# A change to a kernel

A Trainium2 kernel in Tile for eight cores. Each change is traced through the code before it is run; then its result is given, and at the end why.

## The inputs

From the reference program:

~~~python
kernel_name = 'mk_sandwich_d1_jaxref_r8_ac9704'
~~~

The reference program's inputs, by name, type and shape, before any split over the cores:

~~~text
L0_attn_x: bfloat16 [16, 512, 128]
L0_attn_Wq: bfloat16 [128, 512]
L0_attn_Wk: bfloat16 [128, 512]
L0_attn_Wv: bfloat16 [128, 512]
L0_attn_Wo: bfloat16 [512, 128]
L0_ffn_w1_w: bfloat16 [512, 128]
L0_ffn_w1_s: bfloat16 [512]
L0_ffn_w2_w: bfloat16 [512, 128]
L0_ffn_w2_s: bfloat16 [512]
L0_ffn_h1_w: bfloat16 [512, 512]
L0_ffn_h1_s: bfloat16 [512]
L0_ffn_h2_w: bfloat16 [512, 512]
L0_ffn_h2_s: bfloat16 [512]
L0_ffn_w3_w: bfloat16 [128, 512]
L0_ffn_w3_s: bfloat16 [128]
~~~

## The kernel

This version passes the check below.

~~~python
import numpy as np
import ml_dtypes
import concourse.bass as bass
import concourse.tile as tile
from concourse import mybir
BF = mybir.dt.bfloat16
F = mybir.dt.float32
AF = mybir.ActivationFunctionType
OP = mybir.AluOpType
GAMMA = 0.99
EPS = 1e-5
ACT_P = (
    (("As", 0), ("Ms", 0), ("A2", 0)),
    (("As", 0), ("Ms", 0), ("A2", 0), ("Ms", 1)),
)
NB = 2
T = 512
def input_shard_spec():
    return {"L0_attn_x": (("core_a", "core_b", "hbm"), None, None)}
def _tables():
    p = np.arange(128)
    j = np.arange(4)
    eps2 = EPS * GAMMA ** (-2.0 * (4 * p[:, None] + j[None, :]))
    ginv = GAMMA ** (-1.0 * (p[:, None] + 128 * j[None, :]))
    gt = np.broadcast_to(GAMMA ** np.arange(T)[None, :], (128, T))
    return np.ascontiguousarray(np.concatenate([eps2, ginv, gt], axis=1).astype(np.float32))
def kernel(tc, ins, outs):
    nc = tc.nc
    out = outs[0]
    x = ins["L0_attn_x"]
    tab_d = nc.inline_tensor(_tables(), name="ktab")
    from contextlib import ExitStack
    with ExitStack() as es:
        cp = es.enter_context(tc.sbuf_pool(name="const", bufs=1))
        wp = es.enter_context(tc.sbuf_pool(name="work", bufs=2))
        pp = es.enter_context(tc.psum_pool(name="pp", bufs=2))
        def sc_pair():
            return pp.tile([128, 1024], F, name="sc")
        def gn_bank(dt=F):
            return pp.tile([128, 512 if dt == F else 1024], dt, name="gn" if dt == F else "gnb", tag="gn", bufs=4)
        xn = cp.tile([128, NB, 4, 128], BF, name="xn")
        tab = cp.tile([128, 8 + T], F, name="tab")
        wqkv = cp.tile([128, 3, 512], BF, name="wqkv")
        Wo = cp.tile([128, 4, 128], BF, name="Wo")
        nc.sync.dma_start(out=xn[:, 0], in_=x[0].rearrange("(p j) d -> p j d", j=4))
        nc.scalar.dma_start(out=wqkv[:, 0], in_=ins["L0_attn_Wq"][:, :])
        nc.sync.dma_start(out=wqkv[:, 1], in_=ins["L0_attn_Wk"][:, :])
        nc.sync.dma_start(out=wqkv[:, 2], in_=ins["L0_attn_Wv"][:, :])
        nc.sync.dma_start(out=tab[:], in_=tab_d[:])
        nc.sync.dma_start(out=xn[:, 1], in_=x[1].rearrange("(p j) d -> p j d", j=4))
        raw = {}
        raw_h = cp.tile([128, 2, 4, 512], BF, name="raw_h", tag="every0")
        for n, ko, ki in (("w1", 4, 1), ("w2", 4, 1), ("h1", 4, 4), ("h2", 4, 4), ("w3", 1, 4)):
            w = raw_h[:, int(n[1]) - 1] if n in ("h1", "h2") else cp.tile([128, ko, ki * 128], BF, name="raw_" + n)[:]
            nc.sync.dma_start(out=w, in_=ins[f"L0_ffn_{n}_w"].rearrange("(k p) i -> p k i", p=128))
            sv = cp.tile([128, ko], BF, name="s_" + n)
            nc.sync.dma_start(out=sv[:], in_=ins[f"L0_ffn_{n}_s"].rearrange("(k p) -> p k", p=128))
            raw[n] = (w, sv, ko, ki)
        nc.sync.dma_start(out=Wo[:], in_=ins["L0_attn_Wo"].rearrange("(g p) d -> p g d", p=128))
        eps2 = tab[:, 0:4]
        ginv = tab[:, 4:8]
        gt = tab[:, 8:8 + T]
        eps1 = cp.tile([128, 4], F, name="eps1")
        nc.vector.memset(eps1[:], EPS)
        mhalf = cp.tile([128, 4], F, name="mhalf")
        nc.vector.memset(mhalf[:], -0.5)
        warm = cp.tile([128, 4], F, name="warm")
        nc.gpsimd.tensor_tensor(warm[:], eps1[:], mhalf[:], op=OP.pow)
        ident = cp.tile([128, 128], BF, name="ident")
        m_le = cp.tile([128, 128], BF, name="m_le")
        m_lt = cp.tile([128, 128], BF, name="m_lt")
        m_bd = cp.tile([128, 128], BF, name="m_bd")
        for m in (ident, m_le, m_lt, m_bd):
            nc.vector.memset(m[:], 1.0)
        tri = dict(pattern=[[1, 128]], fill=0.0, base=0, channel_multiplier=-1)
        nc.gpsimd.affine_select(ident[:], ident[:], compare_op=OP.is_equal, **tri)
        nc.gpsimd.affine_select(m_le[:], m_le[:], compare_op=OP.is_ge, **tri)
        nc.gpsimd.affine_select(m_lt[:], m_lt[:], compare_op=OP.is_gt, **tri)
        bd3 = m_bd[:].rearrange("p (b r) -> p b r", r=32)
        nc.gpsimd.affine_select(bd3, bd3, pattern=[[-32, 4], [0, 32]], compare_op=OP.is_ge, fill=0.0, base=0, channel_multiplier=1)
        nc.gpsimd.affine_select(bd3, bd3, pattern=[[32, 4], [0, 32]], compare_op=OP.is_ge, fill=0.0, base=31, channel_multiplier=-1)
        wT = {}
        def prep_scale(n, k0, k1):
            w, sv, ko, ki = raw[n]
            for k in range(k0, k1):
                if ki * ko > 4:
                    nc.vector.tensor_scalar(w[:, k], w[:, k], sv[:, k:k + 1], None, op0=OP.mult)
                else:
                    nc.gpsimd.tensor_tensor(w[:, k], w[:, k], sv[:, k:k + 1].broadcast_to([128, ki * 128]), op=OP.mult)
        def prep_tr(n, i0, per, eng):
            w, sv, ko, ki = raw[n]
            if n not in wT:
                wT[n] = cp.tile([128, ki, ko * 128], BF, name="T_" + n)
            ps = gn_bank(BF)
            for i in range(i0, i0 + per):
                for k in range(ko):
                    c = ((i - i0) * ko + k) * 128
                    nc.tensor.transpose(ps[:, c:c + 128], w[:, k, i * 128:(i + 1) * 128], ident[:])
            dst = wT[n][:, i0:i0 + per].rearrange("p a b -> p (a b)")
            if eng:
                nc.vector.tensor_copy(dst, ps[:, 0:512])
            else:
                nc.scalar.copy(dst, ps[:, 0:512])
        def all_prep():
            prep_scale("w1", 0, 4)
            prep_scale("w2", 0, 4)
            yield
            prep_tr("w1", 0, 1, 1)
            prep_scale("w3", 0, 1)
            yield
            prep_tr("w2", 0, 1, 0)
            prep_scale("h1", 0, 2)
            yield
            prep_tr("w3", 0, 4, 1)
            prep_scale("h1", 2, 4)
            yield
            for i in range(4):
                prep_tr("h1", i, 1, i % 2)
                prep_scale("h2", i, i + 1)
                yield
            for i in range(4):
                prep_tr("h2", i, 1, i % 2)
                yield
        def rstd_of(mv, eps_ap, name):
            r = wp.tile([128, 4], F, name=name)
            ea = eps1[:] if eps_ap is None else eps_ap
            nc.gpsimd.tensor_tensor(r[:], mv[:, :, 1], ea, op=OP.add)
            nc.gpsimd.tensor_tensor(r[:], r[:], mhalf[:], op=OP.pow)
            return r
        def stats(src4, name):
            st = wp.tile([128, 4, 6], F, name=name + "_st")
            mv = wp.tile([128, 4, 2], F, name=name + "_mv")
            for j in range(4):
                nc.vector.bn_stats(st[:, j], src4[:, j])
                nc.vector.bn_aggr(mv[:, j], st[:, j])
            return mv
        def norm_steps(src4, name, dst_view):
            mv = stats(src4, name)
            r = rstd_of(mv, None, name + "_r")
            yield
            xh = wp.tile([128, 4, 128], BF, name=name + "_xh")
            for j in range(4):
                nc.vector.tensor_scalar(xh[:, j], src4[:, j], mv[:, j, 0:1], r[:, j:j + 1], op0=OP.subtract, op1=OP.mult)
            ps = gn_bank(BF)
            for j in range(4):
                nc.tensor.transpose(ps[:, j * 128:(j + 1) * 128], xh[:, j], ident[:])
            yield
            nc.vector.tensor_copy(dst_view, ps[:, 0:512].rearrange("d (j p) -> d j p", j=4))
            yield
        class Unit:
            def __init__(self, b, g, xT, oT):
                self.b, self.g, self.xT, self.oT = b, g, xT, oT
                self.acts = ACT_P[(b * 4 + g) % len(ACT_P)]
            def pT(self):
                gc = slice(self.g * 128, (self.g + 1) * 128)
                out = []
                for w in range(2):
                    ps = gn_bank()
                    nc.tensor.matmul(ps[:], wqkv[:, w, gc], self.xT[:], start=True, stop=True)
                    t = wp.tile([128, T], BF, name="qkT"[w] + "T", bufs=3)
                    nc.scalar.copy(t[:], ps[:])
                    out.append(t)
                self.qT, self.kT = out
            def pN(self):
                gc = slice(self.g * 128, (self.g + 1) * 128)
                gb = ginv.unsqueeze(2).broadcast_to([128, 4, 128])
                out = []
                for w in (1, 2, 0):
                    ps = gn_bank()
                    for i in range(4):
                        nc.tensor.matmul(ps[:, i * 128:(i + 1) * 128], self.xT[:, i * 128:(i + 1) * 128], wqkv[:, w, gc], start=True, stop=True, skip_group_check=True)
                    t = wp.tile([128, 4, 128], BF, name="qkv"[w] + "n", bufs=3)
                    pv = ps[:].rearrange("p (i d) -> p i d", i=4)
                    if w == 2:
                        nc.vector.tensor_tensor(t[:], pv, gb, op=OP.mult)
                    else:
                        nc.scalar.copy(t[:], pv)
                    if w == 1:
                        self.kw = wp.tile([128, 4, 128], BF, name="kw", bufs=3)
                        nc.gpsimd.tensor_tensor(self.kw[:], t[:], gb, op=OP.mult)
                    out.append(t)
                self.kn, self.vn, self.qn = out
            def state(self, lh, rh, name):
                ps = gn_bank()
                for i in range(3):
                    for n in range(i, 3):
                        nc.tensor.matmul(ps[:, n * 128:(n + 1) * 128], lh[:, i], rh[:, i],
                                         start=(i == 0 and n == 0), stop=True, skip_group_check=True)
                t = wp.tile([128, 3, 128], BF, name=name)
                nc.vector.tensor_tensor(t[:], ps[:, 0:384].rearrange("p (n d) -> p n d", n=3),
                                        m_bd[:].unsqueeze(1).broadcast_to([128, 3, 128]), op=OP.mult)
                return t
            def scores(self, lT, rT, strict, nm, bufs):
                t = wp.tile([128, 4, 4, 128], BF, name=nm, bufs=bufs)
                for hp in range(2):
                    ps = sc_pair()
                    for i in range(4):
                        for h in (2 * hp, 2 * hp + 1):
                            c = (h % 2) * 512 + i * 128
                            nc.tensor.matmul(ps[:, c:c + 128],
                                             lT[32 * h:32 * h + 32, i * 128:(i + 1) * 128],
                                             rT[32 * h:32 * h + 32, i * 128:(i + 1) * 128],
                                             start=True, stop=True, skip_group_check=True)
                    bv = ps[:].rearrange("p (s t) -> p s t", t=128)
                    tv = t[:, 2 * hp:2 * hp + 2].rearrange("p h s t -> p (h s) t")
                    if (nm, hp) in self.acts:
                        nc.scalar.copy(tv, bv)
                        nc.gpsimd.affine_select(tv, tv, pattern=[[0, 8], [1, 128]],
                                                compare_op=OP.is_gt if strict else OP.is_ge,
                                                fill=0.0, base=0, channel_multiplier=-1)
                    else:
                        nc.vector.tensor_tensor(tv, bv, (m_lt if strict else m_le)[:].unsqueeze(1).broadcast_to([128, 8, 128]), op=OP.mult)
                return t
            def intra(self, bank, lh, mat):
                for i in range(4):
                    for h in range(4):
                        nc.tensor.matmul(bank[32 * h:32 * h + 32, i * 128:(i + 1) * 128], lh[:, i, h * 32:h * 32 + 32], mat[:, h, i],
                                         start=False, stop=True, skip_group_check=True)
            def inter(self, bank, S, R, first):
                for i in range(1, 4):
                    nc.tensor.matmul(bank[:, i * 128:(i + 1) * 128], S[:, i - 1], R[:, i * 128:(i + 1) * 128],
                                     start=(first and i == 1), stop=True, skip_group_check=True)
            def sA(self):
                self.As = self.scores(self.kT, self.qT, False, "As", 3)
            def sM(self):
                self.Ms = self.scores(self.qT, self.kT, True, "Ms", 2)
            def sA2(self):
                self.A2 = self.scores(self.qT, self.wT, False, "A2", 2)
            def sCS(self):
                self.Ss = self.state(self.kn, self.kw, "Ss")
                self.Cs = self.state(self.qn, self.vn, "Cs")
            def sG(self):
                self.Gs = self.state(self.kn, self.Yn, "Gs")
            def sw(self):
                wb = gn_bank()
                self.inter(wb, self.Ss, self.qT, True)
                self.intra(wb, self.kw, self.As)
                self.wT = wp.tile([128, T], BF, name="wT")
                nc.vector.tensor_tensor(self.wT[:], wb[:], gt, op=OP.mult)
            def sY(self):
                yb = gn_bank()
                for i in range(1, 4):
                    nc.tensor.matmul(yb[:, i * 128:(i + 1) * 128], self.kT[:, i * 128:(i + 1) * 128], self.Cs[:, i - 1],
                                     start=(i == 1), stop=True, skip_group_check=True)
                for i in range(4):
                    for h in range(4):
                        nc.tensor.matmul(yb[:, i * 128 + h * 32:i * 128 + h * 32 + 32], self.Ms[:, h, i], self.vn[:, i, h * 32:h * 32 + 32],
                                         start=False, stop=True, skip_group_check=True)
                self.Yn = wp.tile([128, 4, 128], BF, name="Yn")
                nc.scalar.mul(self.Yn[:].rearrange("p i d -> p (i d)"), yb[:], -1.0)
            def so(self):
                bank = gn_bank()
                self.inter(bank, self.Cs, self.wT, True)
                self.inter(bank, self.Gs, self.qT, False)
                self.intra(bank, self.Yn, self.As)
                self.intra(bank, self.vn, self.A2)
                nc.scalar.copy(self.oT[:, self.g], bank[:])
        def post_steps(b, oT, res):
            ps = gn_bank()
            for j in range(4):
                for g in range(4):
                    nc.tensor.matmul(ps[:, j * 128:(j + 1) * 128],
                                     oT[:, g].rearrange("p (t j) -> p j t", j=4)[:, j], Wo[:, g],
                                     start=(g == 0), stop=(g == 3))
            yield
            y4 = ps[:].rearrange("p (j d) -> p j d", j=4)
            mv = stats(y4, "ln2")
            r = rstd_of(mv, eps2, "ln2_r")
            yield
            yl = wp.tile([128, 4, 128], BF, name="yl")
            for j in range(4):
                nc.vector.tensor_scalar(yl[:, j], y4[:, j], mv[:, j, 0:1], r[:, j:j + 1], op0=OP.subtract, op1=OP.mult)
            x2 = wp.tile([128, 4, 128], F, name="x2")
            nc.vector.tensor_tensor(x2[:], yl[:], xn[:, b], op=OP.add)
            x2T = wp.tile([128, T], BF, name="x2T")
            yield
            yield from norm_steps(x2, "ln3", x2T[:].rearrange("d (j p) -> d j p", j=4))
            h0 = wp.tile([128, 4, T], BF, name="h0", bufs=1)
            for k in range(4):
                p1, p2 = gn_bank(), gn_bank()
                for nm, p in (("w1", p1), ("w2", p2)):
                    nc.tensor.matmul(p[:], wT[nm][:, 0, k * 128:(k + 1) * 128], x2T[:], start=True, stop=True)
                g = wp.tile([128, T], BF, name="silu")
                nc.scalar.activation(g[:], p1[:], AF.Silu)
                nc.vector.tensor_tensor(h0[:, k], p2[:], g[:], op=OP.mult)
                yield
            cur = h0
            for n in ("h1", "h2"):
                nx = wp.tile([128, 4, T], BF, name="act_" + n, bufs=1)
                for k in range(4):
                    p = gn_bank()
                    for i in range(4):
                        nc.tensor.matmul(p[:], wT[n][:, i, k * 128:(k + 1) * 128], cur[:, i], start=(i == 0), stop=(i == 3))
                    nc.scalar.activation(nx[:, k], p[:], AF.Gelu)
                    yield
                cur = nx
            ps = gn_bank()
            for j in range(4):
                for i in range(4):
                    nc.tensor.matmul(ps[:, j * 128:(j + 1) * 128], cur[:, i, j * 128:(j + 1) * 128], wT["w3"][:, i],
                                     start=(i == 0), stop=(i == 3))
            y4 = ps[:].rearrange("p (j d) -> p j d", j=4)
            mv = stats(y4, "ln4")
            r = rstd_of(mv, None, "ln4_r")
            yield
            yl = wp.tile([128, 4, 128], BF, name="yl4")
            for j in range(4):
                nc.vector.tensor_scalar(yl[:, j], y4[:, j], mv[:, j, 0:1], r[:, j:j + 1], op0=OP.subtract, op1=OP.mult)
            final = cp.tile([128, 4, 128], BF, name=f"final{b}")
            nc.vector.tensor_tensor(final[:], yl[:], x2[:], op=OP.add)
            res.append(final)
            yield
        every = [cp.tile([128, 8, 512], BF, name=f"every{b}", tag=f"every{b}") for b in range(NB)]
        def send(b, final):
            with tc.collective(replica_groups=[list(range(8))], shared_outs=[every[b][:]], sems=1) as cc:
                (recv,) = cc.sems
                cc.remote_dma_broadcast_einops(every[b][:], final[:].rearrange("p j d -> p (j d)"), remote_sem=recv, repeat="R p f -> S p R f")
                cc.wait_inc(recv, 16, acquire=[every[b][:]])
            ov = out.rearrange("(r b) (p j) d -> p r b (j d)", b=NB, j=4)
            for r in range(0, 8, 4):
                nc.sync.dma_start(out=ov[:, r:r + 4, b], in_=every[b][:, r:r + 4])
        xTs = [wp.tile([128, T], BF, name="xT") for _ in range(NB)]
        oTs = [wp.tile([128, 4, T], BF, name="oT") for _ in range(NB)]
        U = [Unit(b, g, xTs[b], oTs[b]) for b in range(NB) for g in range(4)]
        ln1 = [norm_steps(xn[:, b], "ln1", xTs[b][:].rearrange("d (p j) -> d j p", j=4)) for b in range(NB)]
        done = []
        prep = all_prep()
        post = post_steps(0, oTs[0], done)
        side = [None]
        per = (0, 2, 2, 2, 1, 1, 2, 2)
        def run_side(k):
            for _ in range(k):
                if side[0] is not None and next(side[0], "end") == "end":
                    side[0] = None
        ET = mybir.EngineType
        with tc.manual_schedule(engines={ET.PE, ET.Activation, ET.DVE, ET.Pool}):
            for _ in ln1[0]:
                pass
            U[0].pT()
            U[0].pN()
            next(ln1[1])
            U[0].sA()
            next(ln1[1])
            U[1].pT()
            U[0].sM()
            next(ln1[1])
            U[0].sCS()
            U[1].pN()
            for n in range(8):
                if n == 1:
                    side[0] = prep
                has1, has2 = n + 1 < 8, n + 2 < 8
                if has1:
                    U[n + 1].sA()
                U[n].sw()
                if n > 0:
                    U[n - 1].so()
                if n == 4:
                    side[0] = post
                run_side(per[n])
                if has1:
                    U[n + 1].sM()
                U[n].sY()
                if has1:
                    U[n + 1].sCS()
                run_side(per[n])
                U[n].sA2()
                if has2:
                    U[n + 2].pT()
                U[n].sG()
                if has2:
                    U[n + 2].pN()
                run_side(per[n])
            U[7].so()
            run_side(100)
        send(0, done[0])
        for _ in post_steps(1, oTs[1], done):
            pass
        send(1, done[1])
~~~

## The check

Each version is built for the chip and then run in the instruction-level simulator with its race detector on. The run must end, and the outputs must be finite and agree with the reference within bounds. A version can fail by a data race, a semaphore race, a deadlock, NaN or inf, wrong values, a read of memory that it has not written, or a refusal by the build. The simulator fills memory that was never written with NaN and refuses most reads of bytes that still belong to an earlier tile. Tile gives a tile its slot at its first write; tiles of one tag take their slots in the order in which the code first writes them, while other ready work may be reordered; a deadlock over slots is found when the kernel is built.

## Change 1, to the kernel above

~~~diff
--- before.py
+++ after.py
@@ -20,7 +20,7 @@
 def _tables():
     p = np.arange(128)
     j = np.arange(4)
-    eps2 = EPS * GAMMA ** (-2.0 * (4 * p[:, None] + j[None, :]))
+    eps2 = EPS * GAMMA ** (-2.0 * (2 * p[:, None] + 256 * (j // 2)[None, :] + (j % 2)[None, :]))
     ginv = GAMMA ** (-1.0 * (p[:, None] + 128 * j[None, :]))
     gt = np.broadcast_to(GAMMA ** np.arange(T)[None, :], (128, T))
     return np.ascontiguousarray(np.concatenate([eps2, ginv, gt], axis=1).astype(np.float32))
@@ -38,21 +38,21 @@
             return pp.tile([128, 1024], F, name="sc")
         def gn_bank(dt=F):
             return pp.tile([128, 512 if dt == F else 1024], dt, name="gn" if dt == F else "gnb", tag="gn", bufs=4)
-        xn = cp.tile([128, NB, 4, 128], BF, name="xn")
+        xn = cp.tile([128, NB, 2, 2, 128], BF, name="xn")
         tab = cp.tile([128, 8 + T], F, name="tab")
         wqkv = cp.tile([128, 3, 512], BF, name="wqkv")
         Wo = cp.tile([128, 4, 128], BF, name="Wo")
-        nc.sync.dma_start(out=xn[:, 0], in_=x[0].rearrange("(p j) d -> p j d", j=4))
+        xv = x.rearrange("b (h p j) d -> p b h j d", h=2, j=2)
+        nc.sync.dma_start(out=xn[:, 0], in_=xv[:, 0])
         nc.scalar.dma_start(out=wqkv[:, 0], in_=ins["L0_attn_Wq"][:, :])
         nc.sync.dma_start(out=wqkv[:, 1], in_=ins["L0_attn_Wk"][:, :])
         nc.sync.dma_start(out=wqkv[:, 2], in_=ins["L0_attn_Wv"][:, :])
         nc.sync.dma_start(out=tab[:], in_=tab_d[:])
-        nc.sync.dma_start(out=xn[:, 1], in_=x[1].rearrange("(p j) d -> p j d", j=4))
+        nc.sync.dma_start(out=xn[:, 1], in_=xv[:, 1])
         raw = {}
-        raw_h = cp.tile([128, 2, 4, 512], BF, name="raw_h", tag="every0")
         for n, ko, ki in (("w1", 4, 1), ("w2", 4, 1), ("h1", 4, 4), ("h2", 4, 4), ("w3", 1, 4)):
-            w = raw_h[:, int(n[1]) - 1] if n in ("h1", "h2") else cp.tile([128, ko, ki * 128], BF, name="raw_" + n)[:]
-            nc.sync.dma_start(out=w, in_=ins[f"L0_ffn_{n}_w"].rearrange("(k p) i -> p k i", p=128))
+            w = cp.tile([128, ko, ki * 128], BF, name="raw_" + n)
+            nc.sync.dma_start(out=w[:], in_=ins[f"L0_ffn_{n}_w"].rearrange("(k p) i -> p k i", p=128))
             sv = cp.tile([128, ko], BF, name="s_" + n)
             nc.sync.dma_start(out=sv[:], in_=ins[f"L0_ffn_{n}_s"].rearrange("(k p) -> p k", p=128))
             raw[n] = (w, sv, ko, ki)
@@ -66,6 +66,8 @@
         nc.vector.memset(mhalf[:], -0.5)
         warm = cp.tile([128, 4], F, name="warm")
         nc.gpsimd.tensor_tensor(warm[:], eps1[:], mhalf[:], op=OP.pow)
+        zero = cp.tile([128, 512], BF, name="zero")
+        nc.vector.memset(zero[:], 0.0)
         ident = cp.tile([128, 128], BF, name="ident")
         m_le = cp.tile([128, 128], BF, name="m_le")
         m_lt = cp.tile([128, 128], BF, name="m_lt")
@@ -73,12 +75,14 @@
         for m in (ident, m_le, m_lt, m_bd):
             nc.vector.memset(m[:], 1.0)
         tri = dict(pattern=[[1, 128]], fill=0.0, base=0, channel_multiplier=-1)
-        nc.gpsimd.affine_select(ident[:], ident[:], compare_op=OP.is_equal, **tri)
-        nc.gpsimd.affine_select(m_le[:], m_le[:], compare_op=OP.is_ge, **tri)
-        nc.gpsimd.affine_select(m_lt[:], m_lt[:], compare_op=OP.is_gt, **tri)
         bd3 = m_bd[:].rearrange("p (b r) -> p b r", r=32)
-        nc.gpsimd.affine_select(bd3, bd3, pattern=[[-32, 4], [0, 32]], compare_op=OP.is_ge, fill=0.0, base=0, channel_multiplier=1)
-        nc.gpsimd.affine_select(bd3, bd3, pattern=[[32, 4], [0, 32]], compare_op=OP.is_ge, fill=0.0, base=31, channel_multiplier=-1)
+        def build_ident():
+            nc.gpsimd.affine_select(ident[:], ident[:], compare_op=OP.is_equal, **tri)
+            nc.gpsimd.affine_select(m_le[:], m_le[:], compare_op=OP.is_ge, **tri)
+        def build_masks():
+            nc.gpsimd.affine_select(m_lt[:], m_lt[:], compare_op=OP.is_gt, **tri)
+            nc.gpsimd.affine_select(bd3, bd3, pattern=[[-32, 4], [0, 32]], compare_op=OP.is_ge, fill=0.0, base=0, channel_multiplier=1)
+            nc.gpsimd.affine_select(bd3, bd3, pattern=[[32, 4], [0, 32]], compare_op=OP.is_ge, fill=0.0, base=31, channel_multiplier=-1)
         wT = {}
         def prep_scale(n, k0, k1):
             w, sv, ko, ki = raw[n]
@@ -122,84 +126,104 @@
                 prep_tr("h2", i, 1, i % 2)
                 yield
         def rstd_of(mv, eps_ap, name):
-            r = wp.tile([128, 4], F, name=name)
-            ea = eps1[:] if eps_ap is None else eps_ap
-            nc.gpsimd.tensor_tensor(r[:], mv[:, :, 1], ea, op=OP.add)
-            nc.gpsimd.tensor_tensor(r[:], r[:], mhalf[:], op=OP.pow)
+            r = wp.tile([128, 2], F, name=name)
+            nc.gpsimd.tensor_tensor(r[:], mv[:, :, 1], eps_ap, op=OP.add)
+            nc.gpsimd.tensor_tensor(r[:], r[:], mhalf[:, 0:2], op=OP.pow)
             return r
-        def stats(src4, name):
-            st = wp.tile([128, 4, 6], F, name=name + "_st")
-            mv = wp.tile([128, 4, 2], F, name=name + "_mv")
-            for j in range(4):
-                nc.vector.bn_stats(st[:, j], src4[:, j])
+        def stats(src2, name):
+            st = wp.tile([128, 2, 6], F, name=name + "_st")
+            mv = wp.tile([128, 2, 2], F, name=name + "_mv")
+            for j in range(2):
+                nc.vector.bn_stats(st[:, j], src2[:, j])
+            for j in range(2):
                 nc.vector.bn_aggr(mv[:, j], st[:, j])
             return mv
-        def norm_steps(src4, name, dst_view):
-            mv = stats(src4, name)
-            r = rstd_of(mv, None, name + "_r")
-            yield
-            xh = wp.tile([128, 4, 128], BF, name=name + "_xh")
-            for j in range(4):
-                nc.vector.tensor_scalar(xh[:, j], src4[:, j], mv[:, j, 0:1], r[:, j:j + 1], op0=OP.subtract, op1=OP.mult)
+        def normed(dst, src2, mv, r):
+            for j in range(2):
+                nc.vector.tensor_scalar(dst[:, j], src2[:, j], mv[:, j, 0:1], r[:, j:j + 1], op0=OP.subtract, op1=OP.mult)
+        def norm_steps(src2, name, dst_view, gap):
+            mv = stats(src2, name)
+            r = rstd_of(mv, eps1[:, 0:2], name + "_r")
+            for _ in range(gap):
+                yield
+            xh = wp.tile([128, 2, 128], BF, name=name + "_xh")
+            normed(xh, src2, mv, r)
             ps = gn_bank(BF)
-            for j in range(4):
+            for j in range(2):
                 nc.tensor.transpose(ps[:, j * 128:(j + 1) * 128], xh[:, j], ident[:])
-            yield
-            nc.vector.tensor_copy(dst_view, ps[:, 0:512].rearrange("d (j p) -> d j p", j=4))
-            yield
+            if gap:
+                yield
+            nc.vector.tensor_copy(dst_view, ps[:, 0:256].rearrange("d (j p) -> d j p", j=2))
         class Unit:
-            def __init__(self, b, g, xT, oT):
-                self.b, self.g, self.xT, self.oT = b, g, xT, oT
-                self.acts = ACT_P[(b * 4 + g) % len(ACT_P)]
+            def __init__(self, idx, b, h, gp, xT, oT, prev):
+                self.b, self.h, self.gp, self.oT, self.prev = b, h, gp, oT, prev
+                self.xT = xT[:, 256 * h:256 * h + 256]
+                self.acts = ACT_P[idx % len(ACT_P)]
+                self.gc = [slice((2 * gp + gl) * 128, (2 * gp + gl + 1) * 128) for gl in range(2)]
             def pT(self):
-                gc = slice(self.g * 128, (self.g + 1) * 128)
                 out = []
                 for w in range(2):
                     ps = gn_bank()
-                    nc.tensor.matmul(ps[:], wqkv[:, w, gc], self.xT[:], start=True, stop=True)
-                    t = wp.tile([128, T], BF, name="qkT"[w] + "T", bufs=3)
+                    for gl in range(2):
+                        nc.tensor.matmul(ps[:, gl * 256:(gl + 1) * 256], wqkv[:, w, self.gc[gl]], self.xT, start=True, stop=True, skip_group_check=True)
+                    t = wp.tile([128, 512], BF, name="qk"[w] + "T", bufs=3)
                     nc.scalar.copy(t[:], ps[:])
                     out.append(t)
                 self.qT, self.kT = out
             def pN(self):
-                gc = slice(self.g * 128, (self.g + 1) * 128)
-                gb = ginv.unsqueeze(2).broadcast_to([128, 4, 128])
+                gb = ginv[:, 2 * self.h:2 * self.h + 2].unsqueeze(2).broadcast_to([128, 2, 256])
+                cols = slice(self.gp * 256, self.gp * 256 + 256)
                 out = []
                 for w in (1, 2, 0):
                     ps = gn_bank()
-                    for i in range(4):
-                        nc.tensor.matmul(ps[:, i * 128:(i + 1) * 128], self.xT[:, i * 128:(i + 1) * 128], wqkv[:, w, gc], start=True, stop=True, skip_group_check=True)
-                    t = wp.tile([128, 4, 128], BF, name="qkv"[w] + "n", bufs=3)
-                    pv = ps[:].rearrange("p (i d) -> p i d", i=4)
+                    for i in range(2):
+                        nc.tensor.matmul(ps[:, i * 256:(i + 1) * 256], self.xT[:, i * 128:(i + 1) * 128], wqkv[:, w, cols], start=True, stop=True, skip_group_check=True)
+                    t = wp.tile([128, 2, 256], BF, name="qkv"[w] + "n", bufs=5)
+                    pv = ps[:].rearrange("p (i d) -> p i d", i=2)
                     if w == 2:
                         nc.vector.tensor_tensor(t[:], pv, gb, op=OP.mult)
                     else:
                         nc.scalar.copy(t[:], pv)
                     if w == 1:
-                        self.kw = wp.tile([128, 4, 128], BF, name="kw", bufs=3)
+                        self.kw = wp.tile([128, 2, 256], BF, name="kw", bufs=5)
                         nc.gpsimd.tensor_tensor(self.kw[:], t[:], gb, op=OP.mult)
                     out.append(t)
                 self.kn, self.vn, self.qn = out
-            def state(self, lh, rh, name):
+            def state_mm(self, ps, src, names, i, first):
+                for z, (lh, rh) in enumerate(names):
+                    L, R = getattr(src, lh), getattr(src, rh)
+                    for gl in range(2):
+                        c = slice(gl * 128, (gl + 1) * 128)
+                        o = (2 * z + gl) * 128
+                        nc.tensor.matmul(ps[:, o:o + 128], L[:, i, c], R[:, i, c],
+                                         start=(first and z == 0 and gl == 0), stop=True, skip_group_check=True)
+            def state_evac(self, dst, ps, nz):
+                nc.vector.tensor_tensor(dst, ps[:, 0:nz * 256].rearrange("p (z d) -> p z d", d=128),
+                                        m_bd[:].unsqueeze(1).broadcast_to([128, 2 * nz, 128]), op=OP.mult)
+            def state_a(self, names, tag):
+                nz = len(names)
                 ps = gn_bank()
-                for i in range(3):
-                    for n in range(i, 3):
-                        nc.tensor.matmul(ps[:, n * 128:(n + 1) * 128], lh[:, i], rh[:, i],
-                                         start=(i == 0 and n == 0), stop=True, skip_group_check=True)
-                t = wp.tile([128, 3, 128], BF, name=name)
-                nc.vector.tensor_tensor(t[:], ps[:, 0:384].rearrange("p (n d) -> p n d", n=3),
-                                        m_bd[:].unsqueeze(1).broadcast_to([128, 3, 128]), op=OP.mult)
+                t = wp.tile([128, 2, 2 * nz, 128], BF, name=tag)
+                if self.h == 1:
+                    for i in range(2):
+                        self.state_mm(ps, self.prev, names, i, i == 0)
+                    self.state_evac(t[:, 0], ps, nz)
+                return ps, t, names
+            def state_b(self, part):
+                ps, t, names = part
+                self.state_mm(ps, self, names, 0, self.h == 0)
+                self.state_evac(t[:, 1], ps, len(names))
                 return t
             def scores(self, lT, rT, strict, nm, bufs):
                 t = wp.tile([128, 4, 4, 128], BF, name=nm, bufs=bufs)
                 for hp in range(2):
                     ps = sc_pair()
-                    for i in range(4):
+                    for s in range(4):
                         for h in (2 * hp, 2 * hp + 1):
-                            c = (h % 2) * 512 + i * 128
+                            c = (h % 2) * 512 + s * 128
                             nc.tensor.matmul(ps[:, c:c + 128],
-                                             lT[32 * h:32 * h + 32, i * 128:(i + 1) * 128],
-                                             rT[32 * h:32 * h + 32, i * 128:(i + 1) * 128],
+                                             lT[32 * h:32 * h + 32, s * 128:(s + 1) * 128],
+                                             rT[32 * h:32 * h + 32, s * 128:(s + 1) * 128],
                                              start=True, stop=True, skip_group_check=True)
                     bv = ps[:].rearrange("p (s t) -> p s t", t=128)
                     tv = t[:, 2 * hp:2 * hp + 2].rearrange("p h s t -> p (h s) t")
@@ -212,168 +236,210 @@
                         nc.vector.tensor_tensor(tv, bv, (m_lt if strict else m_le)[:].unsqueeze(1).broadcast_to([128, 8, 128]), op=OP.mult)
                 return t
             def intra(self, bank, lh, mat):
-                for i in range(4):
+                for s in range(4):
+                    gl, il = s // 2, s % 2
                     for h in range(4):
-                        nc.tensor.matmul(bank[32 * h:32 * h + 32, i * 128:(i + 1) * 128], lh[:, i, h * 32:h * 32 + 32], mat[:, h, i],
+                        c0 = gl * 128 + h * 32
+                        nc.tensor.matmul(bank[32 * h:32 * h + 32, s * 128:(s + 1) * 128], lh[:, il, c0:c0 + 32], mat[:, h, s],
                                          start=False, stop=True, skip_group_check=True)
+            def inter_slots(self):
+                return [(gl, il, slice((2 * gl + il) * 128, (2 * gl + il + 1) * 128)) for il in ((1,) if self.h == 0 else (0, 1)) for gl in range(2)]
             def inter(self, bank, S, R, first):
-                for i in range(1, 4):
-                    nc.tensor.matmul(bank[:, i * 128:(i + 1) * 128], S[:, i - 1], R[:, i * 128:(i + 1) * 128],
-                                     start=(first and i == 1), stop=True, skip_group_check=True)
+                for n, (gl, il, c) in enumerate(self.inter_slots()):
+                    nc.tensor.matmul(bank[:, c], S[:, il, gl], R[:, c], start=(first and n == 0), stop=True, skip_group_check=True)
             def sA(self):
                 self.As = self.scores(self.kT, self.qT, False, "As", 3)
             def sM(self):
                 self.Ms = self.scores(self.qT, self.kT, True, "Ms", 2)
             def sA2(self):
                 self.A2 = self.scores(self.qT, self.wT, False, "A2", 2)
-            def sCS(self):
-                self.Ss = self.state(self.kn, self.kw, "Ss")
-                self.Cs = self.state(self.qn, self.vn, "Cs")
-            def sG(self):
-                self.Gs = self.state(self.kn, self.Yn, "Gs")
-            def sw(self):
-                wb = gn_bank()
-                self.inter(wb, self.Ss, self.qT, True)
-                self.intra(wb, self.kw, self.As)
-                self.wT = wp.tile([128, T], BF, name="wT")
-                nc.vector.tensor_tensor(self.wT[:], wb[:], gt, op=OP.mult)
+            def cs_a(self):
+                self.pCS = self.state_a((("kn", "kw"), ("qn", "vn")), "CS")
+            def cs_b(self):
+                t = self.state_b(self.pCS)
+                self.Ss, self.Cs = t[:, :, 0:2], t[:, :, 2:4]
+            def g_a(self):
+                self.pG = self.state_a((("kn", "Yn"),), "Gs")
+            def g_b(self):
+                self.Gs = self.state_b(self.pG)
+            def w_inter(self):
+                self.wb = gn_bank()
+                self.inter(self.wb, self.Ss, self.qT, True)
+            def w_intra(self):
+                self.intra(self.wb, self.kw, self.As)
+                self.wT = wp.tile([128, 512], BF, name="wT")
+                nc.vector.tensor_tensor(self.wT[:].rearrange("p (g t) -> p g t", g=2), self.wb[:].rearrange("p (g t) -> p g t", g=2),
+                                        gt[:, self.h * 256:self.h * 256 + 256].unsqueeze(1).broadcast_to([128, 2, 256]), op=OP.mult)
             def sY(self):
                 yb = gn_bank()
-                for i in range(1, 4):
-                    nc.tensor.matmul(yb[:, i * 128:(i + 1) * 128], self.kT[:, i * 128:(i + 1) * 128], self.Cs[:, i - 1],
-                                     start=(i == 1), stop=True, skip_group_check=True)
-                for i in range(4):
+                for n, (gl, il, c) in enumerate(self.inter_slots()):
+                    nc.tensor.matmul(yb[:, (il * 2 + gl) * 128:(il * 2 + gl + 1) * 128], self.kT[:, c], self.Cs[:, il, gl],
+                                     start=(n == 0), stop=True, skip_group_check=True)
+                for s in range(4):
+                    gl, il = s // 2, s % 2
                     for h in range(4):
-                        nc.tensor.matmul(yb[:, i * 128 + h * 32:i * 128 + h * 32 + 32], self.Ms[:, h, i], self.vn[:, i, h * 32:h * 32 + 32],
+                        c0 = gl * 128 + h * 32
+                        nc.tensor.matmul(yb[:, il * 256 + c0:il * 256 + c0 + 32], self.Ms[:, h, s], self.vn[:, il, c0:c0 + 32],
                                          start=False, stop=True, skip_group_check=True)
-                self.Yn = wp.tile([128, 4, 128], BF, name="Yn")
+                self.Yn = wp.tile([128, 2, 256], BF, name="Yn", bufs=5)
                 nc.scalar.mul(self.Yn[:].rearrange("p i d -> p (i d)"), yb[:], -1.0)
-            def so(self):
-                bank = gn_bank()
-                self.inter(bank, self.Cs, self.wT, True)
-                self.inter(bank, self.Gs, self.qT, False)
-                self.intra(bank, self.Yn, self.As)
-                self.intra(bank, self.vn, self.A2)
-                nc.scalar.copy(self.oT[:, self.g], bank[:])
-        def post_steps(b, oT, res):
+            def o_inter(self):
+                self.ob = gn_bank()
+                self.inter(self.ob, self.Cs, self.wT, True)
+                self.inter(self.ob, self.Gs, self.qT, False)
+            def o_intra(self):
+                self.intra(self.ob, self.Yn, self.As)
+                self.intra(self.ob, self.vn, self.A2)
+                nc.scalar.copy(self.oT[:, 2 * self.gp:2 * self.gp + 2].rearrange("p g t -> p (g t)"), self.ob[:])
+        def post_steps(b, h, oT, send, gap):
             ps = gn_bank()
-            for j in range(4):
+            for j in range(2):
                 for g in range(4):
                     nc.tensor.matmul(ps[:, j * 128:(j + 1) * 128],
-                                     oT[:, g].rearrange("p (t j) -> p j t", j=4)[:, j], Wo[:, g],
+                                     oT[:, g].rearrange("p (t j) -> p j t", j=2)[:, j], Wo[:, g],
                                      start=(g == 0), stop=(g == 3))
-            yield
-            y4 = ps[:].rearrange("p (j d) -> p j d", j=4)
-            mv = stats(y4, "ln2")
-            r = rstd_of(mv, eps2, "ln2_r")
-            yield
-            yl = wp.tile([128, 4, 128], BF, name="yl")
-            for j in range(4):
-                nc.vector.tensor_scalar(yl[:, j], y4[:, j], mv[:, j, 0:1], r[:, j:j + 1], op0=OP.subtract, op1=OP.mult)
-            x2 = wp.tile([128, 4, 128], F, name="x2")
-            nc.vector.tensor_tensor(x2[:], yl[:], xn[:, b], op=OP.add)
-            x2T = wp.tile([128, T], BF, name="x2T")
-            yield
-            yield from norm_steps(x2, "ln3", x2T[:].rearrange("d (j p) -> d j p", j=4))
-            h0 = wp.tile([128, 4, T], BF, name="h0", bufs=1)
-            for k in range(4):
+            y2 = wp.tile([128, 2, 128], F, name="y2")
+            nc.scalar.copy(y2[:].rearrange("p j d -> p (j d)"), ps[:, 0:256])
+            yield
+            mv = stats(y2, "ln2")
+            r = rstd_of(mv, eps2[:, 2 * h:2 * h + 2], "ln2_r")
+            for _ in range(gap):
+                yield
+            yl = wp.tile([128, 2, 128], BF, name="yl")
+            normed(yl, y2, mv, r)
+            x2 = wp.tile([128, 2, 128], F, name="x2", bufs=3)
+            nc.vector.tensor_tensor(x2[:], yl[:], xn[:, b, h], op=OP.add)
+            x2T = wp.tile([128, 256], BF, name="x2T")
+            yield
+            yield from norm_steps(x2, "ln3", x2T[:].rearrange("d (j p) -> d j p", j=2), gap)
+            yield
+            h0 = wp.tile([128, 4, 256], BF, name="h0")
+            flat = lambda ap: ap.rearrange("p a t -> p (a t)")
+            for k2 in range(2):
                 p1, p2 = gn_bank(), gn_bank()
                 for nm, p in (("w1", p1), ("w2", p2)):
-                    nc.tensor.matmul(p[:], wT[nm][:, 0, k * 128:(k + 1) * 128], x2T[:], start=True, stop=True)
-                g = wp.tile([128, T], BF, name="silu")
+                    for kk in range(2):
+                        k = 2 * k2 + kk
+                        nc.tensor.matmul(p[:, kk * 256:(kk + 1) * 256], wT[nm][:, 0, k * 128:(k + 1) * 128], x2T[:], start=True, stop=True, skip_group_check=True)
+                g = wp.tile([128, 512], BF, name="silu")
                 nc.scalar.activation(g[:], p1[:], AF.Silu)
-                nc.vector.tensor_tensor(h0[:, k], p2[:], g[:], op=OP.mult)
+                nc.vector.tensor_tensor(flat(h0[:, 2 * k2:2 * k2 + 2]), p2[:], g[:], op=OP.mult)
                 yield
             cur = h0
             for n in ("h1", "h2"):
-                nx = wp.tile([128, 4, T], BF, name="act_" + n, bufs=1)
-                for k in range(4):
+                nx = wp.tile([128, 4, 256], BF, name="act_" + n)
+                for k2 in range(2):
                     p = gn_bank()
-                    for i in range(4):
-                        nc.tensor.matmul(p[:], wT[n][:, i, k * 128:(k + 1) * 128], cur[:, i], start=(i == 0), stop=(i == 3))
-                    nc.scalar.activation(nx[:, k], p[:], AF.Gelu)
+                    for kk in range(2):
+                        k = 2 * k2 + kk
+                        for i in range(4):
+                            nc.tensor.matmul(p[:, kk * 256:(kk + 1) * 256], wT[n][:, i, k * 128:(k + 1) * 128], cur[:, i], start=(i == 0), stop=(i == 3), skip_group_check=True)
+                    nc.scalar.activation(flat(nx[:, 2 * k2:2 * k2 + 2]), p[:], AF.Gelu)
                     yield
                 cur = nx
             ps = gn_bank()
-            for j in range(4):
+            for j in range(2):
                 for i in range(4):
                     nc.tensor.matmul(ps[:, j * 128:(j + 1) * 128], cur[:, i, j * 128:(j + 1) * 128], wT["w3"][:, i],
                                      start=(i == 0), stop=(i == 3))
-            y4 = ps[:].rearrange("p (j d) -> p j d", j=4)
-            mv = stats(y4, "ln4")
-            r = rstd_of(mv, None, "ln4_r")
-            yield
-            yl = wp.tile([128, 4, 128], BF, name="yl4")
-            for j in range(4):
-                nc.vector.tensor_scalar(yl[:, j], y4[:, j], mv[:, j, 0:1], r[:, j:j + 1], op0=OP.subtract, op1=OP.mult)
-            final = cp.tile([128, 4, 128], BF, name=f"final{b}")
+            y2 = wp.tile([128, 2, 128], F, name="y2")
+            nc.scalar.copy(y2[:].rearrange("p j d -> p (j d)"), ps[:, 0:256])
+            yield
+            mv = stats(y2, "ln4")
+            r = rstd_of(mv, eps1[:, 0:2], "ln4_r")
+            for _ in range(gap):
+                yield
+            yl = wp.tile([128, 2, 128], BF, name="yl4")
+            normed(yl, y2, mv, r)
+            final = cp.tile([128, 2, 128], BF, name=f"final{b}{h}")
             nc.vector.tensor_tensor(final[:], yl[:], x2[:], op=OP.add)
-            res.append(final)
-            yield
-        every = [cp.tile([128, 8, 512], BF, name=f"every{b}", tag=f"every{b}") for b in range(NB)]
-        def send(b, final):
-            with tc.collective(replica_groups=[list(range(8))], shared_outs=[every[b][:]], sems=1) as cc:
-                (recv,) = cc.sems
-                cc.remote_dma_broadcast_einops(every[b][:], final[:].rearrange("p j d -> p (j d)"), remote_sem=recv, repeat="R p f -> S p R f")
-                cc.wait_inc(recv, 16, acquire=[every[b][:]])
-            ov = out.rearrange("(r b) (p j) d -> p r b (j d)", b=NB, j=4)
+            for _ in range(gap):
+                yield
+            send(2 * b + h, final)
+        every = [cp.tile([128, 8, 256], BF, name=f"every{k}") for k in range(4)]
+        ov = out.rearrange("(r b) (h p j) d -> p b h r (j d)", b=NB, h=2, j=2)
+        def send(k, final):
+            cc.remote_dma_broadcast_einops(every[k][:], final[:].rearrange("p j d -> p (j d)"), remote_sem=cc.sems[k], repeat="R p f -> S p R f")
+        def store(k):
+            cc.wait_inc(cc.sems[k], 16, acquire=[every[k][:]])
             for r in range(0, 8, 4):
-                nc.sync.dma_start(out=ov[:, r:r + 4, b], in_=every[b][:, r:r + 4])
+                nc.sync.dma_start(out=ov[:, k // 2, k % 2, r:r + 4], in_=every[k][:, r:r + 4])
         xTs = [wp.tile([128, T], BF, name="xT") for _ in range(NB)]
-        oTs = [wp.tile([128, 4, T], BF, name="oT") for _ in range(NB)]
-        U = [Unit(b, g, xTs[b], oTs[b]) for b in range(NB) for g in range(4)]
-        ln1 = [norm_steps(xn[:, b], "ln1", xTs[b][:].rearrange("d (p j) -> d j p", j=4)) for b in range(NB)]
-        done = []
-        prep = all_prep()
-        post = post_steps(0, oTs[0], done)
-        side = [None]
-        per = (0, 2, 2, 2, 1, 1, 2, 2)
-        def run_side(k):
+        oTs = [wp.tile([128, 4, 256], BF, name="oT", bufs=4) for _ in range(4)]
+        U = []
+        for idx in range(8):
+            b, h, gp = idx // 4, (idx // 2) % 2, idx % 2
+            U.append(Unit(idx, b, h, gp, xTs[b], oTs[2 * b + h], U[idx - 2] if h else None))
+        def ln1(b, h, gap):
+            return norm_steps(xn[:, b, h], "ln1", xTs[b][:, 256 * h:256 * h + 256].rearrange("d (p j) -> d j p", j=2), gap)
+        lanes = []
+        def point(k=1):
             for _ in range(k):
-                if side[0] is not None and next(side[0], "end") == "end":
-                    side[0] = None
+                for ln in list(lanes):
+                    if next(ln, "end") == "end":
+                        lanes.remove(ln)
+        def ln1_rest():
+            for b, h in ((0, 1), (1, 0), (1, 1)):
+                yield from ln1(b, h, 2)
+                yield
         ET = mybir.EngineType
-        with tc.manual_schedule(engines={ET.PE, ET.Activation, ET.DVE, ET.Pool}):
-            for _ in ln1[0]:
-                pass
-            U[0].pT()
-            U[0].pN()
-            next(ln1[1])
-            U[0].sA()
-            next(ln1[1])
-            U[1].pT()
-            U[0].sM()
-            next(ln1[1])
-            U[0].sCS()
-            U[1].pN()
-            for n in range(8):
-                if n == 1:
-                    side[0] = prep
-                has1, has2 = n + 1 < 8, n + 2 < 8
-                if has1:
-                    U[n + 1].sA()
-                U[n].sw()
-                if n > 0:
-                    U[n - 1].so()
-                if n == 4:
-                    side[0] = post
-                run_side(per[n])
-                if has1:
-                    U[n + 1].sM()
-                U[n].sY()
-                if has1:
-                    U[n + 1].sCS()
-                run_side(per[n])
-                U[n].sA2()
-                if has2:
-                    U[n + 2].pT()
-                U[n].sG()
-                if has2:
-                    U[n + 2].pN()
-                run_side(per[n])
-            U[7].so()
-            run_side(100)
-        send(0, done[0])
-        for _ in post_steps(1, oTs[1], done):
-            pass
-        send(1, done[1])
+        with tc.collective(replica_groups=[list(range(8))], shared_outs=[e[:] for e in every], sems=4) as cc:
+            with tc.manual_schedule(engines={ET.PE, ET.Activation, ET.DVE, ET.Pool}):
+                build_ident()
+                wm = gn_bank()
+                for _ in range(12):
+                    nc.tensor.matmul(wm[:], zero[:, 0:128], zero[:], start=True, stop=True)
+                for _ in ln1(0, 0, 0):
+                    pass
+                build_masks()
+                U[0].pT()
+                U[0].pN()
+                U[1].pT()
+                U[0].sA()
+                U[1].pN()
+                U[0].sM()
+                U[0].cs_a()
+                U[0].cs_b()
+                lanes.append(ln1_rest())
+                point(2)
+                for n in range(8):
+                    if n == 0:
+                        lanes.append(all_prep())
+                    has1, has2 = n + 1 < 8, n + 2 < 8
+                    if has1:
+                        U[n + 1].sA()
+                    U[n].w_inter()
+                    if n > 0:
+                        U[n - 1].o_inter()
+                    U[n].w_intra()
+                    point()
+                    if n > 0:
+                        U[n - 1].o_intra()
+                    if n in (2, 4, 6):
+                        lanes.append(post_steps((n - 2) // 4, (n // 2 - 1) % 2, oTs[n // 2 - 1], send, 2))
+                    point()
+                    if has1:
+                        U[n + 1].sM()
+                    U[n].sY()
+                    if has1:
+                        U[n + 1].cs_a()
+                    point()
+                    if has1:
+                        U[n + 1].cs_b()
+                    point()
+                    U[n].g_a()
+                    U[n].sA2()
+                    if has2:
+                        U[n + 2].pT()
+                    U[n].g_b()
+                    point()
+                    if has2:
+                        U[n + 2].pN()
+                    point()
+                U[7].o_inter()
+                U[7].o_intra()
+                lanes.append(post_steps(1, 1, oTs[3], send, 1))
+                while lanes:
+                    point()
+                for k in range(4):
+                    store(k)
~~~

### Trace

1. Hunks in order.
 - `eps2`: exponent follows token 256h+2p+j.
 - `xn` becomes `[128, NB, 2, 2, 128]`, loaded through `xv`. `raw_h` and its tag `every0` go; h1 and h2 get own tiles.
 - New `zero` tile; the mask selects move into `build_ident` and `build_masks`.
 - `rstd_of`, `stats`, `normed`, `norm_steps` work on 2 blocks of 128 tokens, with `gap` yields.
 - `Unit` covers half a sequence (`h`) and two groups (`gp`). State is split into `state_a`/`state_b`, and the w and o stages into inter/intra. Buffers of `kn`, `vn`, `qn`, `kw`, `Yn` become 5.
 - `post_steps` handles 256 tokens; PSUM is copied to `y2`.
 - Four `every` tiles, one collective with 4 semaphores around the manual schedule; lanes replace `side`.

2. Do the token maps agree? `"b (h p j) d -> p b h j d"` puts token 256h+2p+j in `xn[p,b,h,j]`. The `xT` slice begins at 256h and is viewed `"d (p j) -> d j p"`, so column 256h+2p+j receives it. `eps2` column c=2h+j has exponent 2p+256(c//2)+c%2, the same token; `eps2[:, 2 * h:2 * h + 2]` selects it. The out-projection takes `"p (t j) -> p j t"`, so row p is local token 2p+j. `ov` uses `(h p j)` again. The maps agree.

3. Projections. `pT` writes columns 0:256 and 256:512 of one 2 KiB bank, both with start. The Trainium skill's PSUM page says that `first_mm` clears bits and not data; neither half accumulates, so the first half survives. `pN` writes `[il, gl*128+d]`, two matmuls of 256 columns. `ginv[:, 2h:2h+2]` matches positions p+128(2h+il). `kw` on Pool reads only SBUF. Closed.

4. State, unit 0 (h=0). `state_a` writes nothing and never touches `prev=None`. `state_b` runs `state_mm(ps, self, names, 0, True)`: one start at z=0, gl=0, the other three column blocks find bits clear and overwrite. Only `t[:, 1]` is written. Is `t[:, 0]` read? `inter_slots` yields il in `(1,)` for h=0, and `w_inter`, `sY`, `o_inter` all use it. No unwritten read.

5. State, unit 2 (h=1, prev unit 0). `state_a` sums prev blocks 0 and 1, the evacuation fills `t[:, 0]`, then `state_b` adds own block 0 without start, and `t[:, 1]` is filled. The bits stay set, since the same page says that VectorE reads or writes do not change them, provided the bank is not handed on; `ps` is accessed again in `state_b`, so it is not released. Tile orders the evacuation against the later write. For `CS` the columns are Ss 0:256 and Cs 256:512, matching `t[:, :, 0:2]` and `t[:, :, 2:4]`. Four mask blocks match `2 * nz`.

6. Do the inter/intra groups accumulate correctly? In `w_inter` the first matmul is 128 partitions with start, clearing all four quadrants of `wb`. The il=0 columns for h=0 stay bit-clear, so `w_intra` overwrites there and adds elsewhere. `o_inter` starts once with Cs; Gs adds; intra Yn overwrites or adds, and A2 adds. `o_inter` lies between `w_inter` and `w_intra` but is in another live tile, hence another bank. `sY` uses output column (il*2+gl)*128, and its intra part il*256+gl*128+32h: equal. Output of `o_intra` is gl*256+t, as the `oT` view wants.

7. Slot lifetimes. `qT`/`kT`, 3: at n, pT(n+2) needs n, n+1, n+2; n-1's last use is `o_inter` earlier in n. `As`, 3: sA(n+1) with n and n-1 live. `CS` and `Gs`, 2: U[n-1] is last used by `o_inter` in trip n, before U[n+1].cs_a or U[n].g_b. `kn`, 5: U[0].kn is last read by U[2].g_a at n=2; U[5].pN is at the end of n=3. `Yn`, 5: U[0].Yn is last read at n=2, while U[5].Yn comes at n=5. `A2`, `Ms`, `wT`, 2: at most two live. All fit.

8. PSUM: `sc` 2×2 banks plus `gn` 4 banks is 8. Can four `gn` slots deadlock in the fixed order? Held across calls are `wb`, `ob`, the h=1 `CS` bank from `cs_a` to `cs_b`, and a norm bank across one yield. Start of n: wb + ob + one norm bank = 3. A point after `cs_a`, n=1: CS + ln1 bank + prep bank = 3. A point with `ob`: ob + post's p1, p2 = 3. `g_a` with one pT bank and a norm bank = 3.

9. Could two post lanes pile up? A lane gets 5+6+1=12 steps before the next is appended. With gap 2 a lane takes 20 steps, so A13..A20 run with B1..B8. B holds its ln3 bank from B7 to B8, when A is at steps 19 and 20 holding none. For the final lane with gap 1, its norm bank is allocated at step 5 beside lane 2's step 16, past the w3 bank, which is copied at once into `y2`. No total reaches five. `y2`, 2 slots: B's first `y2` is read through B4; A's second is written at A15, beside B3. Two live, and A's first is long finished. `x2` has three slots.

10. Are lane results ready before use? `ln1_rest` takes 4 steps per block, `point(2)` gives two, and trip 0's first two points finish block (0,1) before U[2].pT. Block (1,0) finishes at step 8, in trip 0; (1,1) in trip 1. `all_prep` has 12 yields over trips 0 and 1, so `wT` is complete before the first post lane reaches h0 in trip 3. Masks: `build_masks` precedes sM and `cs_b`; `m_le` is in `build_ident`. n=2 appends post after U[1].o_intra, so `oTs[0]` has both halves; 4, 6 and the tail match (0,1), (1,0), (1,1). `zero` is memset before the `wm` matmuls; `wm` is read by nobody and is released after its writes.

11. h0 and h layers: each bank holds two 256-column groups finished one after another, so the second start harms nothing. `flat` gives 512 contiguous columns matching the bank.

12. Collective. Can one send's increment satisfy another's wait? `remote_sem=cc.sems[k]` and `wait_inc(cc.sems[k], 16, ...)` use a semaphore per k, and each `every[k]` is a separate tile. The outgoing DMA reads `every[k]` after the wait that acquires it. `raw_h` no longer shares space with `every0`, so no earlier tile sits in the landing space. All cores send k=0..3 in one order and wait only after all sends, so no wait precedes a send it needs. How the builder nests the manual schedule in the collective is not printed.

13. Space: the constants grow by 9 KiB at most (raw tiles no longer shared, `zero`), far from the limit.

14. No fault stands. The riskiest new access is the accumulation of `state_b` into a bank read between its halves; it closes with `start=(first and z == 0 and gl == 0)` with first false for h=1, and the tile still live. The remaining doubt is the unprinted nesting of collective and manual schedule. The forecast is a pass.

Verdict before the run: it passes the check (chance of passing: 82 in 100).

### Result

The version passed the check.

## Why change 1 passed

A near version deadlocked:

~~~text
concourse.bass_interp.DeadlockException: Deadlock detected!
Tile gn_1988 (needed by I-1990, InstMatmult from kernel.py::200) is waiting for a slot of tag 'gn' (without tag= or offset=, a tile's tag is its name) of pool 'pp' (bufs=4); all of that tag's slots are held by gn_1858, gn_1965, gn_1972, gn_1979.
If the tiles on a line above must be live at the same time, raise bufs= for their tag or give some of them another tag.
Core 0, ins I-1991, InstMatmult from kernel.py::200 deadlocked waiting for instruction I-1990, InstMatmult from kernel.py::200 to start in instruction I-1991
[cut]
~~~

From that version to this one:

~~~diff
--- before.py
+++ after.py
@@ -190,26 +190,29 @@
                     out.append(t)
                 self.kn, self.vn, self.qn = out
-            def state_a(self, lh, rh, name):
+            def state_mm(self, ps, src, names, i, first):
+                for z, (lh, rh) in enumerate(names):
+                    L, R = getattr(src, lh), getattr(src, rh)
+                    for gl in range(2):
+                        c = slice(gl * 128, (gl + 1) * 128)
+                        o = (2 * z + gl) * 128
+                        nc.tensor.matmul(ps[:, o:o + 128], L[:, i, c], R[:, i, c],
+                                         start=(first and z == 0 and gl == 0), stop=True, skip_group_check=True)
+            def state_evac(self, dst, ps, nz):
+                nc.vector.tensor_tensor(dst, ps[:, 0:nz * 256].rearrange("p (z d) -> p z d", d=128),
+                                        m_bd[:].unsqueeze(1).broadcast_to([128, 2 * nz, 128]), op=OP.mult)
+            def state_a(self, names, tag):
+                nz = len(names)
                 ps = gn_bank()
-                t = wp.tile([128, 2, 2, 128], BF, name=name)
+                t = wp.tile([128, 2, 2 * nz, 128], BF, name=tag)
                 if self.h == 1:
-                    L, R = getattr(self.prev, lh), getattr(self.prev, rh)
                     for i in range(2):
-                        for gl in range(2):
-                            c = slice(gl * 128, (gl + 1) * 128)
-                            nc.tensor.matmul(ps[:, c], L[:, i, c], R[:, i, c], start=(i == 0 and gl == 0), stop=True, skip_group_check=True)
-                    self.evac_state(t[:, 0], ps)
-                return ps, t, lh, rh
+                        self.state_mm(ps, self.prev, names, i, i == 0)
+                    self.state_evac(t[:, 0], ps, nz)
+                return ps, t, names
             def state_b(self, part):
-                ps, t, lh, rh = part
-                L, R = getattr(self, lh), getattr(self, rh)
-                for gl in range(2):
-                    c = slice(gl * 128, (gl + 1) * 128)
-                    nc.tensor.matmul(ps[:, c], L[:, 0, c], R[:, 0, c], start=(self.h == 0 and gl == 0), stop=True, skip_group_check=True)
-                self.evac_state(t[:, 1], ps)
+                ps, t, names = part
+                self.state_mm(ps, self, names, 0, self.h == 0)
+                self.state_evac(t[:, 1], ps, len(names))
                 return t
-            def evac_state(self, dst, ps):
-                nc.vector.tensor_tensor(dst, ps[:, 0:256].rearrange("p (g d) -> p g d", g=2),
-                                        m_bd[:].unsqueeze(1).broadcast_to([128, 2, 128]), op=OP.mult)
             def scores(self, lT, rT, strict, nm, bufs):
                 t = wp.tile([128, 4, 4, 128], BF, name=nm, bufs=bufs)
@@ -252,11 +255,10 @@
                 self.A2 = self.scores(self.qT, self.wT, False, "A2", 2)
             def cs_a(self):
-                self.pS = self.state_a("kn", "kw", "Ss")
-                self.pC = self.state_a("qn", "vn", "Cs")
+                self.pCS = self.state_a((("kn", "kw"), ("qn", "vn")), "CS")
             def cs_b(self):
-                self.Ss = self.state_b(self.pS)
-                self.Cs = self.state_b(self.pC)
+                t = self.state_b(self.pCS)
+                self.Ss, self.Cs = t[:, :, 0:2], t[:, :, 2:4]
             def g_a(self):
-                self.pG = self.state_a("kn", "Yn", "Gs")
+                self.pG = self.state_a((("kn", "Yn"),), "Gs")
             def g_b(self):
                 self.Gs = self.state_b(self.pG)
@@ -297,6 +299,7 @@
                                      oT[:, g].rearrange("p (t j) -> p j t", j=2)[:, j], Wo[:, g],
                                      start=(g == 0), stop=(g == 3))
-            yield
-            y2 = ps[:, 0:256].rearrange("p (j d) -> p j d", j=2)
+            y2 = wp.tile([128, 2, 128], F, name="y2")
+            nc.scalar.copy(y2[:].rearrange("p j d -> p (j d)"), ps[:, 0:256])
+            yield
             mv = stats(y2, "ln2")
             r = rstd_of(mv, eps2[:, 2 * h:2 * h + 2], "ln2_r")
@@ -340,6 +343,7 @@
                     nc.tensor.matmul(ps[:, j * 128:(j + 1) * 128], cur[:, i, j * 128:(j + 1) * 128], wT["w3"][:, i],
                                      start=(i == 0), stop=(i == 3))
-            yield
-            y2 = ps[:, 0:256].rearrange("p (j d) -> p j d", j=2)
+            y2 = wp.tile([128, 2, 128], F, name="y2")
+            nc.scalar.copy(y2[:].rearrange("p j d -> p (j d)"), ps[:, 0:256])
+            yield
             mv = stats(y2, "ln4")
             r = rstd_of(mv, eps1[:, 0:2], "ln4_r")
@@ -402,6 +406,4 @@
                     if n == 0:
                         lanes.append(all_prep())
-                    if n in (2, 4, 6):
-                        lanes.append(post_steps((n - 2) // 4, (n // 2 - 1) % 2, oTs[n // 2 - 1], send, 2))
                     has1, has2 = n + 1 < 8, n + 2 < 8
                     if has1:
@@ -414,4 +416,6 @@
                     if n > 0:
                         U[n - 1].o_intra()
+                    if n in (2, 4, 6):
+                        lanes.append(post_steps((n - 2) // 4, (n // 2 - 1) % 2, oTs[n // 2 - 1], send, 2))
                     point()
                     if has1:
@@ -421,8 +425,8 @@
                         U[n + 1].cs_a()
                     point()
-                    U[n].g_a()
                     if has1:
                         U[n + 1].cs_b()
                     point()
+                    U[n].g_a()
                     U[n].sA2()
                     if has2:
~~~

The bank count of tag `gn` (bufs=4) is where it could most easily have broken. The near run's message names five tiles: `gn_1988` needs a slot, and `gn_1858`, `gn_1965`, `gn_1972`, `gn_1979` hold all four. Counting ids through the printed code places this in trip n=6:
- 1858: the new post lane's out-projection, kept because `y2` was a view of `ps` across the gap yields.
- 1965 and 1972: `pS` and `pC` of U[7], seven ids each.
- 1979: the older lane's w3 bank, one tile and eight matmuls.
- 1988: U[6]'s `g_a`, whose first matmul is I-1990.

`g_a` preceded `cs_b` and the lanes' later points (the next one for the projection, the third for w3), which alone read the four banks for the last time, so in the fixed order of PE and DVE nothing could free one. The rule comes from the message: a tag's live tiles cannot exceed `bufs`.

The passing version packs S and C into one bank (`self.pCS = self.state_a(`), empties the projection banks at once (`nc.scalar.copy(y2[:]...`), moves `g_a` after `cs_b`, and appends the lane after `o_intra`, so w3 falls to the point after `cs_b`. The last move also stops the projection reading `oT` before U[n-1].`o_intra` writes it; the effect of that is not run. The build found no program, so no chip is involved.

The trace in hindsight. Steps 8 and 9 decided it, with step 10's check that post follows `o_intra`.

Step 8 is false in three sums, all overcounts. "`ob` + post's p1, p2 = 3": p1 and p2 come at the fourth and fifth points of a trip, while `ob` is held only at the first. "wb + ob + one norm bank = 3": no norm bank is held at a trip's start, so 2. "`g_a` with one pT bank and a norm bank = 3": no norm bank is held there either. Its list of banks held across calls also leaves out the h=1 G bank, which stays live from `g_a` to `g_b`, although the `g_a` sum counts it. Its n=1 sum of three is right, and no count exceeds four.

Step 13's "far from the limit" was not added up; step 12 and step 14 left the nesting of collective and manual schedule open. The pass settles both for the simulator.

To carry over. When generator lanes are interleaved with a fixed engine order, list for each point, and for each first write of a new tile between points (that tile included), every PSUM tile whose last read or write is still to come, lanes of different age included, and compare the count with the tag's `bufs`.
